# A change to a kernel

A Trainium2 kernel in Tile for eight cores. Each change is traced through the code before it is run; then its result is given, and at the end why.

## The inputs

From the reference program:

~~~python
kernel_name = 'mk_prb_d1_jaxref_r4_2c641e'
~~~

The reference program's inputs, by name, type and shape, before any split over the cores:

~~~text
L0_attn_x: bfloat16 [4, 2048, 256]
L0_attn_Wq: bfloat16 [256, 256]
L0_attn_bq: bfloat16 [256]
L0_attn_Wk: bfloat16 [256, 256]
L0_attn_bk: bfloat16 [256]
L0_attn_Wv: bfloat16 [256, 256]
L0_attn_bv: bfloat16 [256]
L0_ffn_g1: bfloat16 [256]
L0_ffn_Wq: bfloat16 [256, 256]
L0_ffn_Wdkv: bfloat16 [256, 128]
L0_ffn_Wuk: bfloat16 [128, 256]
L0_ffn_Wuv: bfloat16 [128, 256]
L0_ffn_Wo: bfloat16 [256, 256]
L0_ffn_g2: bfloat16 [256]
L0_ffn_gate_w: bfloat16 [256, 8]
L0_ffn_w1: bfloat16 [8, 256, 512]
L0_ffn_w2: bfloat16 [8, 512, 256]
~~~

## The kernel

This version passes the check below. Lines that stand in the diff are not repeated here, as marked.

~~~python
import contextlib
import ml_dtypes
import numpy as np
import concourse.bass as bass
from concourse import mybir
from concourse.kernels.custom_comms.mesh import tile_mesh_allgather_device
BF = mybir.dt.bfloat16
FP = mybir.dt.float32
HF = mybir.dt.float16
U32 = mybir.dt.uint32
ACT = mybir.ActivationFunctionType
OP = mybir.AluOpType
AX = mybir.AxisListType
CEN = 67.0
def input_shard_spec():
    return {"L0_attn_x": (("core_a", "core_b"), None, None)}
def _tables():
    r = np.arange(64)
    pm = np.zeros((2, 128, 64), np.float32)
    for h in range(2):
        pm[h, :64] = r[:, None] <= r[None, :]
        pm[h, 64:] = r[:, None] <= r[None, :] - (1 - h)
    pm = pm.astype(ml_dtypes.bfloat16)
    sm = np.zeros((2, 128, 2, 2, 64), np.float32)
    n = np.arange(128)
    for h in range(2):
        for kb in range(2):
            key = 64 * kb + r
            sm[h, :, kb, 0] = key[None, :] <= n[:, None]
            sm[h, :, kb, 1] = key[None, :] <= n[:, None] - (1 - h)
    sm = ((sm - 1.0) * 30000.0).reshape(2, 128, 256).astype(np.float16)
    p = np.arange(128)
    same = p[:, None] // 16 == p[None, :] // 16
    ch = np.zeros((128, 280), np.float16)
    ch[:, 0:128] = np.eye(128)
    ch[:, 128:256] = same
    ch[:, 256:272] = p[:, None] % 16 == np.arange(16)[None, :]
    ch[:, 272:280] = p[:, None] // 16 == np.arange(8)[None, :]
    cf = np.zeros((128, 9), np.float32)
    cf[16::32, 0] = 1.0
    cf[17::32, 0] = 1.0
    cf[:, 1:9] = np.arange(8)
    return pm, sm, ch, cf
class K:
    pass
def kernel(tc, ins, outs):
    nc = tc.nc
    out = outs[0]
    x = ins["L0_attn_x"]
    pm_np, sm_np, ch_np, cf_np = _tables()
    pid = nc.partition_id()
    h = pid % 2
    oh = 1 - h
    with contextlib.ExitStack() as es:
        cst = es.enter_context(tc.sbuf_pool(name="cst", bufs=1))
        per = es.enter_context(tc.sbuf_pool(name="per", bufs=1))
        wk = es.enter_context(tc.sbuf_pool(name="wk", bufs=2))
        lp = es.enter_context(tc.sbuf_pool(name="lp", bufs=1))
        ps_s = es.enter_context(tc.psum_pool(name="ps_s", bufs=2))
        ps_a = es.enter_context(tc.psum_pool(name="ps_a", bufs=1))
        ps_m = es.enter_context(tc.psum_pool(name="ps_m", bufs=3))
        dr = es.enter_context(tc.tile_pool(name="dr", bufs=1, space=bass.MemoryType.DRAM))
        def misc(shape, dt=FP):
            return ps_m.tile(shape, dt, name="m", tag="m")
        xv = x.rearrange("o (p n two) d -> n (o p) two d", n=128, two=2)
        xr = per.tile([128, 8, 256], BF, name="xr")
        xos = {}
        def load_x(G):
            xos[G] = wk.tile([128, 2, 256], BF, name="xo", tag="xo")
            for t_, e in ((xr[:, 2 * G:2 * G + 2], h), (xos[G][:], oh)):
                nc.sync.dma_start(out=t_, in_=xv[:, 2 * G:2 * G + 2, bass.ds(e, 1), :].rearrange("n p o d -> n p (o d)"))
        load_x(0)
        ch = cst.tile([128, 280], HF, name="ch")
        nc.scalar.dma_start(out=ch[:], in_=nc.inline_tensor(ch_np, name="c_ch")[:, :])
        ident, bt, delta, tsel = ch[:, 0:128], ch[:, 128:256], ch[:, 256:272], ch[:, 272:280]
        cf = cst.tile([128, 9], FP, name="cf")
        nc.scalar.dma_start(out=cf[:], in_=nc.inline_tensor(cf_np, name="c_cf")[:, :])
        kbias, iota8 = cf[:, 0:1], cf[:, 1:9]
        g1 = cst.tile([128, 2], BF, name="g1")
# ... lines 80 to 89 stand in the diff
        wuv = cst.tile([128, 256], BF, name="wuv")
        nc.scalar.dma_start(out=wuv[:], in_=ins["L0_ffn_Wuv"][:, :])
        pm = cst.tile([128, 64], BF, name="pm")
        pmd = nc.inline_tensor(pm_np, name="c_pm")
        nc.sync.dma_start(out=pm[:], in_=pmd[bass.ds(h, 1), :, :].rearrange("o p c -> (o p) c"))
        load_x(1)
        aw = {}
        ab = {}
        for s in "qkv":
            aw[s] = cst.tile([128, 2, 256], BF, name="aw" + s)
            nc.sync.dma_start(out=aw[s][:], in_=ins["L0_attn_W" + s].rearrange("(k p) d -> p k d", p=128))
            ab[s] = cst.tile([128, 2], BF, name="ab" + s)
            nc.sync.dma_start(out=ab[s][:], in_=ins["L0_attn_b" + s].rearrange("(k p) -> p k", p=128))
        wo = cst.tile([128, 2, 256], BF, name="wo")
        nc.sync.dma_start(out=wo[:], in_=ins["L0_ffn_Wo"].rearrange("(k p) d -> p k d", p=128))
        g2 = cst.tile([128, 2], BF, name="g2")
        nc.sync.dma_start(out=g2[:], in_=ins["L0_ffn_g2"].rearrange("(k p) -> p k", p=128))
        gw = cst.tile([128, 2, 8], BF, name="gw")
        nc.sync.dma_start(out=gw[:], in_=ins["L0_ffn_gate_w"].rearrange("(k p) d -> p k d", p=128))
        w1 = cst.tile([128, 8, 2, 512], BF, name="w1")
        w2 = cst.tile([128, 8, 4, 256], BF, name="w2")
        for e in range(8):
            nc.sync.dma_start(out=w1[:, e], in_=ins["L0_ffn_w1"][e].rearrange("(k p) d -> p k d", p=128))
            nc.sync.dma_start(out=w2[:, e], in_=ins["L0_ffn_w2"][e].rearrange("(k p) d -> p k d", p=128))
        neg = cst.tile([128, 8], FP, name="neg")
        nc.gpsimd.memset(neg[:], -0.5)
        wkp = cst.tile([128, 16, 32], BF, name="wkp")
        nc.vector.memset(wkp[:], 0.0)
        wqp = cst.tile([128, 2, 16, 32], BF, name="wqp")
        nc.gpsimd.memset(wqp[:], 0.0)
        amat = []
        for i in range(2):
            a = per.tile([128, 4, 4, 32], HF, name=f"amat{i}")
            nc.vector.memset(a[:], 0.0)
            nc.vector.memset(a[:, :, :, 17:18], -CEN)
# ... lines 125 to 132 stand in the diff
        nc.gpsimd.memset(va[:, :, :, 16:17], 1.0)
        g2f = cst.tile([128, 2], FP, name="g2f")
        nc.gpsimd.tensor_copy(g2f[:], g2[:])
# ... lines 136 to 162 stand in the diff
            mv = wk.tile([128, 4, 2], FP, name="mv", tag="mv")
            for i in range(4):
                st = wk.tile([128, 6], FP, name="st", tag="st")
                nc.vector.bn_stats(st[:], xs[i])
                nc.vector.bn_aggr(mv[:, i], st[:])
                if i % 2:
                    yield
            t = wk.tile([128, 2, 4], FP, name="t", tag="t")
            r = wk.tile([128, 2, 4], FP, name="r", tag="r")
            nb = wk.tile([128, 2, 4], FP, name="nb", tag="nb")
# ... lines 173 to 251 stand in the diff
        accs = {}
        def scores(G, s, ti, last, parts):
            ncol = sum(c for _, _, c in parts)
            ss = ps_s.tile([128, 2, 2, 256], FP, name="s", tag="s")
            pp = wk.tile([128, 2, 2, 256], BF, name="pp", tag="pp", bufs=4)
# ... lines 257 to 263 stand in the diff
            for kb, q0, c in parts:
                if kb >= 4 * G:
                    nc.gpsimd.tensor_tensor(out=pp[:, :, :, o:o + 64].rearrange("p a b c -> p (a b) c"), in0=pp[:, :, :, o:o + 64].rearrange("p a b c -> p (a b) c"), in1=pm[:, None, :].to_broadcast([128, 4, 64]), op=OP.mult)
                o += c
            return pp
        def values(G, s, ti, last, parts, pp):
            if ti == 0:
                acc = ps_a.tile([128, 2, 2, 2, 17], FP, name="acc", tag="acc")
                accs[0] = acc
                nc.tensor.matmul(acc[:].rearrange("p a b c d -> p (a b c d)"), lhsT=ident, rhs=zero[:], start=True, stop=False, skip_group_check=True)
            acc = accs[0]
            o = 0
            for kb, q0, c in parts:
                q = q0
                while q < 256:
                    qe = (q // 128 + 1) * 128
                    m = qe - q
                    for b in range(2):
                        for jj in range(2):
                            nc.tensor.matmul(acc[128 - m:128, q // 128, b, jj, :], lhsT=pp[:, b, jj, o + q - q0:o + qe - q0], rhs=va[:, kb, 4 * s + 2 * b + jj, :], start=False, stop=last, skip_group_check=True)
                    q = qe
                o += c
            if last:
                att = atts[G]
                rv = rl[:, G, s, :].rearrange("p (x j) -> p x j", x=2)
                av = acc[:].rearrange("p x b j d -> p x (b j) d")
                nc.vector.reciprocal(rv, av[:, :, :, 16])
                nc.vector.tensor_tensor(att[:, :, 64 * s:64 * s + 64].rearrange("p x (j d) -> p x j d", j=4), av[:, :, :, 0:16], rv.unsqueeze(3).to_broadcast([128, 2, 4, 16]), op=OP.mult)
        def flush(n):
            while len(pend) > n:
                values(*pend.pop(0))
        def mla(G):
            atts[G] = wk.tile([128, 2, 256], HF, name="att", tag="att", bufs=3)
            units = [[(kb, 0, 256)] for kb in range(4 * G)]
            units += [[(4 * G, 0, 256)], [(4 * G + 1, 64, 192), (4 * G + 3, 192, 64)], [(4 * G + 2, 128, 128)]]
            for s in range(4):
# ... lines 300 to 305 stand in the diff
        L = K()
        L.q8 = [lp.tile([128, 16, 32], HF, name=f"q8{i}") for i in range(2)]
        L.k8 = [lp.tile([128, 16, 32], HF, name=f"k8{i}") for i in range(2)]
        L.bds = [{s: lp.tile([128, 8, 16, 32], HF, name=f"bd{s}{i}") for s in "qkv"} for i in range(2)]
        L.dd = {s: dr.tile([256, 1024], HF, name="d" + s) for s in "qkv"}
        L.src = {s: L.dd[s][:].rearrange("(j d) t -> j d t" if s == "v" else "(i d) t -> d i t", d=16) for s in "qkv"}
        L.R = lp.tile([128, 16, 128], HF, name="R")
        def l0_clear():
            for i in range(2):
                for s in "qkv":
                    for t in range(0, 8, 2):
                        nc.gpsimd.memset(L.bds[i][s][:, t:t + 2].rearrange("p a b c -> p (a b c)").bitcast(FP), 0.0)
                        yield
        def l0_proj(G):
            xnT = wk.tile([128, 2, 256], HF, name="xnT", tag="xnT", bufs=1)
            pt = misc([128, 2, 2, 128], HF)
# ... lines 322 to 328 stand in the diff
                pq = misc([128, 2, 256])
# ... lines 330 to 336 stand in the diff
            for t in range(8):
                for s in "qkv":
                    src = L.src[s][:, :, 128 * t + 32 * qt:128 * t + 32 * qt + 32]
# ... lines 340 to 369 stand in the diff
            dn = misc([8, 512])
            nc.tensor.matmul(dn[:], lhsT=tselb[:], rhs=pt8[:].rearrange("p a b -> p (a b)"), start=True, stop=True)
# ... lines 372 to 384 stand in the diff
                pt = misc([128, 8, 128], HF)
                for i in range(8):
                    nc.tensor.transpose(pt[:, i, :], L.R[:, 8 * hh + i, :], ident)
                for i in range(8):
                    ii = 8 * hh + i
                    nc.vector.tensor_tensor(l0[:, :, 16 * ii:16 * ii + 16], pt[:, i, :].rearrange("p (t d) -> p t d", d=16), rd[:, ii, :].unsqueeze(2).to_broadcast([128, 8, 16]), op=OP.mult)
                    if i % 2:
                        yield
        ov = out.rearrange("b (p n two) d -> b n two p d", n=128, two=2)
        def moe(G):
# ... lines 395 to 456 stand in the diff
                for bb in range(2):
                    for m in range(4):
                        nc.tensor.matmul(py[:, bb, :], lhsT=hs[:, m, 128 * bb:128 * bb + 128], rhs=w2[:, e, m, :], start=(m == 0), stop=(m == 3))
                for bb in range(2):
                    nc.vector.scalar_tensor_tensor(out=ya[:, bb], in0=py[:, bb, :], scalar=comb[:, bb, e:e + 1], in1=ya[:, bb], op0=OP.mult, op1=OP.add)
            prev = None
            for e in range(8):
                hs = wk.tile([128, 4, 256], HF, name="hs", tag="hs")
                for m2 in range(2):
                    ph = misc([128, 2, 256])
                    for mm in range(2):
                        m = 2 * m2 + mm
                        for k in range(2):
                            nc.tensor.matmul(ph[:, mm], lhsT=w1[:, e, k, 128 * m:128 * m + 128], rhs=tT[:, k, :], start=(k == 0), stop=(k == 1))
                    th = wk.tile([128, 2, 256], HF, name="th", tag="th")
                    nc.scalar.activation(th[:], ph[:], ACT.Tanh, scale=0.5)
                    nc.vector.scalar_tensor_tensor(out=hs[:, 2 * m2:2 * m2 + 2, :], in0=th[:], scalar=1.0, in1=ph[:], op0=OP.add, op1=OP.mult)
                    yield
# ... lines 475 to 480 stand in the diff
            ev = wk.tile([128, 8, 512], BF, name="ev", tag="ev", bufs=1)
            tile_mesh_allgather_device(tc, ev[:], yo[:].rearrange("p a d -> p (a d)"), "R p f -> S p R f", replica_groups=[list(range(8))])
            for r in range(8):
                nc.sync.dma_start(out=ov[r // 2, :, r % 2, 2 * G:2 * G + 2, :], in_=ev[:, r, :].rearrange("q (p d) -> q p d", d=256))
        def run(*gens):
            for g in gens:
                for _ in g:
                    pass
        def chain(*gens):
            for g in gens:
                yield from g
        def drive(main, nmain, back, nback):
            done, i, live = 0, 0, True
            for _ in main:
                i += 1
                while live and done * nmain < i * nback:
                    live = next(back, 1) is None
                    done += 1
            while live:
# ... lines 500 to 515 stand in the diff
            while la or lb:
                if la and (not lb or i * nb <= j * na):
                    la = next(a, 1) is None
                    i += 1
                else:
                    lb = next(b, 1) is None
# ... lines 522 to 534 stand in the diff
~~~

## The check

Each version is built for the chip and then run in the instruction-level simulator with its race detector on. The run must end, and the outputs must be finite and agree with the reference within bounds. A version can fail by a data race, a semaphore race, a deadlock, NaN or inf, wrong values, a read of memory that it has not written, or a refusal by the build. The simulator fills memory that was never written with NaN and refuses most reads of bytes that still belong to an earlier tile. Tile gives a tile its slot at its first write; tiles of one tag take their slots in the order in which the code first writes them, while other ready work may be reordered; a deadlock over slots is found when the kernel is built. The race detector takes semaphore waits and drains, with what follows from them, as order. Queue order serves between TensorE's matmuls and transposes, except in the row-tile case below; on another engine it does not order a compute instruction's write after an earlier compute instruction's read, whatever the distance. It also counts as data races, when nothing orders them, two engines on one PSUM bank and 32-partition quadrant, reads included; two matmuls from different row tiles of one tiling mode into one bank and quadrant; and two Pool instructions in which different Q7 cores both read or both write the same 16 partitions, the cores being counted from each operand's start partition. A wait on an engine's compute instruction covers its earlier compute instructions. Most reads of SBUF or PSUM bytes last written under another tensor's name are refused, padding included.

## Change 1, to the kernel above

~~~diff
--- before.py
+++ after.py
@@ -80,10 +80,11 @@
         nc.scalar.dma_start(out=g1[:], in_=ins["L0_ffn_g1"].rearrange("(k p) -> p k", p=128))
         wd = cst.tile([128, 2, 128], BF, name="wd")
         nc.scalar.dma_start(out=wd[:], in_=ins["L0_ffn_Wdkv"].rearrange("(k p) d -> p k d", p=128))
-        wq = cst.tile([128, 2, 256], BF, name="wq")
-        nc.scalar.dma_start(out=wq[:], in_=ins["L0_ffn_Wq"].rearrange("(k p) d -> p k d", p=128))
-        wuk = cst.tile([128, 256], BF, name="wuk")
-        nc.scalar.dma_start(out=wuk[:], in_=ins["L0_ffn_Wuk"][:, :])
+        wtmp = wk.tile([128, 3, 256], BF, name="wtmp", tag="ev", bufs=1)
+        wq = wtmp[:, 0:2]
+        nc.scalar.dma_start(out=wq, in_=ins["L0_ffn_Wq"].rearrange("(k p) d -> p k d", p=128))
+        wuk = wtmp[:, 2]
+        nc.scalar.dma_start(out=wuk, in_=ins["L0_ffn_Wuk"][:, :])
         sm = cst.tile([128, 256], HF, name="sm")
         smd = nc.inline_tensor(sm_np, name="c_sm")
         nc.sync.dma_start(out=sm[:], in_=smd[bass.ds(h, 1), :, :].rearrange("o p c -> (o p) c"))
@@ -125,8 +126,8 @@
             amat.append(a)
         g1f = cst.tile([128, 2], FP, name="g1f")
         nc.vector.tensor_copy(g1f[:], g1[:])
-        nc.vector.tensor_copy(wkp[:, :, 0:16], wuk[:].rearrange("p (h d) -> p h d", d=16))
-        nc.gpsimd.tensor_copy(wqp[:, :, :, 0:16], wq[:].rearrange("p k (h d) -> p k h d", d=16))
+        nc.vector.tensor_copy(wkp[:, :, 0:16], wuk.rearrange("p (h d) -> p h d", d=16))
+        nc.gpsimd.tensor_copy(wqp[:, :, :, 0:16], wq.rearrange("p k (h d) -> p k h d", d=16))
         zero = cst.tile([128, 136], HF, name="zero")
         nc.gpsimd.memset(zero[:], 0.0)
         va = per.tile([128, 16, 16, 17], HF, name="va")
@@ -136,27 +137,32 @@
         abf = cst.tile([128, 3, 2], FP, name="abf")
         for i, s in enumerate("qkv"):
             nc.gpsimd.tensor_copy(abf[:, i, :], ab[s][:])
+        abq = cst.tile([128, 2], FP, name="abq")
+        nc.gpsimd.tensor_scalar(abq[:], abf[:, 0, :], 0.25, None, op0=OP.mult)
         btb = cst.tile([128, 128], BF, name="btb")
         nc.gpsimd.tensor_copy(btb[:], bt)
         tselb = cst.tile([128, 8], BF, name="tselb")
         nc.gpsimd.tensor_copy(tselb[:], tsel)
         xn = per.tile([128, 8, 256], HF, name="xn")
         kT = per.tile([128, 4, 16, 128], HF, name="kT")
-        qz = [per.tile([128, 2, 4, 256], HF, name=f"qz{i}") for i in range(3)]
-        for i in range(3):
-            nc.gpsimd.memset(qz[i][:], 0.0)
-        def setup(G):
-            ev = [0]
-            def evac(out, in_, scale=None, bias=None):
-                ev[0] += 1
-                if G == 0 and ev[0] % 2 == 0:
+        qz = [per.tile([128, 4, 4, 256], HF, name=f"qz{i}") for i in range(2)]
+        for i in range(2):
+            (nc.vector if i == 0 else nc.gpsimd).memset(qz[i][:].rearrange("p a b c -> p (a b c)").bitcast(FP), 0.0)
+        S = [K() for _ in range(4)]
+        def evac(eng, out, in_, scale=None, bias=None):
+            if eng == "a":
+                if scale is None and bias is None:
+                    nc.scalar.copy(out, in_)
+                else:
                     nc.scalar.activation(out, in_, ACT.Identity, bias=0.0 if bias is None else bias, scale=1.0 if scale is None else scale)
-                elif scale is not None:
-                    nc.vector.tensor_scalar(out, in_, scale, None, op0=OP.mult)
-                elif bias is not None:
-                    nc.vector.tensor_scalar(out, in_, bias, None, op0=OP.add)
-                else:
-                    nc.vector.tensor_copy(out, in_)
+            elif scale is not None:
+                nc.vector.tensor_scalar(out, in_, scale, None, op0=OP.mult)
+            elif bias is not None:
+                nc.vector.tensor_scalar(out, in_, bias, None, op0=OP.add)
+            else:
+                nc.vector.tensor_copy(out, in_)
+        def norm(G):
+            o = S[G]
             if G in (1, 2):
                 load_x(G + 1)
             xs = [xr[:, 2 * G], xr[:, 2 * G + 1], xos[G][:, 0], xos[G][:, 1]]
@@ -173,79 +179,94 @@
             nc.vector.tensor_scalar(t[:, 0], mv[:, :, 1], 1.0 + 1e-6, 1e-11, op0=OP.mult, op1=OP.add)
             nc.vector.tensor_scalar(t[:, 1], mv[:, :, 1], 1e-5, None, op0=OP.add)
             nc.gpsimd.tensor_tensor(out=r[:].rearrange("p a b -> p (a b)"), in0=t[:].rearrange("p a b -> p (a b)"), in1=neg[:], op=OP.pow)
+            yield
             for a in range(2):
                 nc.vector.scalar_tensor_tensor(out=nb[:, a], in0=mv[:, :, 0], scalar=-1.0, in1=r[:, a], op0=OP.mult, op1=OP.mult)
+            us = []
+            for i in range(4):
+                u = wk.tile([128, 256], HF, name="u", tag="u", bufs=4)
+                eng = nc.gpsimd if (G or i == 3) else nc.vector
+                eng.tensor_scalar(u[:], xs[i], r[:, 0, i:i + 1], nb[:, 0, i:i + 1], op0=OP.mult, op1=OP.add)
+                us.append(u)
+            for p in range(2):
+                nc.gpsimd.tensor_scalar(xn[:, 2 * G + p], xr[:, 2 * G + p, :], r[:, 1, p:p + 1], nb[:, 1, p:p + 1], op0=OP.mult, op1=OP.add)
+            yield
+            yield
             pt = misc([128, 2, 4, 128], HF)
             for i in range(4):
-                u = wk.tile([128, 256], HF, name="u", tag="u", bufs=4)
-                (nc.vector if G == 0 else nc.gpsimd).tensor_scalar(u[:], xs[i], r[:, 0, i:i + 1], nb[:, 0, i:i + 1], op0=OP.mult, op1=OP.add)
                 for k in range(2):
-                    nc.tensor.transpose(pt[:, k, i, :], u[:, 128 * k:128 * k + 128], ident)
-            hT = wk.tile([128, 2, 512], HF, name="hT", tag="hT", bufs=1)
+                    nc.tensor.transpose(pt[:, k, i, :], us[i][:, 128 * k:128 * k + 128], ident)
+            o.hT = wk.tile([128, 2, 512], HF, name="hT", tag="hT", bufs=1)
             for k in range(2):
-                evac(hT[:, k], pt[:, k].rearrange("p a b -> p (a b)"), scale=g1f[:, k:k + 1])
-            yield
-            cT = wk.tile([128, 4, 2, 64], HF, name="cT", tag="cT")
+                evac("da"[k], o.hT[:, k], pt[:, k].rearrange("p a b -> p (a b)"), scale=g1f[:, k:k + 1])
+            yield
+        def setup(G):
+            hT = S[G].hT
+            cT = wk.tile([128, 4, 2, 64], HF, name="cT", tag="cT", bufs=1)
+            qT = wk.tile([128, 4, 256], HF, name="qT", tag="qT", bufs=1)
             pc = misc([128, 512])
             for k in range(2):
                 nc.tensor.matmul(pc[:], lhsT=wd[:, k, :], rhs=hT[:, k], start=(k == 0), stop=(k == 1))
-            evac(cT[:].rearrange("p a o c -> p o a c"), pc[:].rearrange("p (o a c) -> p o a c", o=2, c=64))
-            yield
-            qT = wk.tile([128, 4, 256], HF, name="qT", tag="qT", bufs=1)
+            evac("d", cT[:].rearrange("p a o c -> p o a c"), pc[:].rearrange("p (o a c) -> p o a c", o=2, c=64))
             for g2_ in range(2):
                 pq = misc([128, 2, 256])
                 for gg in range(2):
                     g = 2 * g2_ + gg
                     for k in range(2):
                         nc.tensor.matmul(pq[:, gg], lhsT=wqp[:, k, 4 * g:4 * g + 4, :].rearrange("p a c -> p (a c)"), rhs=hT[:, k, 0:256], start=(k == 0), stop=(k == 1))
-                evac(qT[:, 2 * g2_:2 * g2_ + 2, :], pq[:], scale=0.25)
+                evac("ad"[g2_], qT[:, 2 * g2_:2 * g2_ + 2, :], pq[:], scale=0.25)
                 yield
             for g in range(4):
                 pk = misc([128, 512])
                 nc.tensor.matmul(pk[:], lhsT=wkp[:, 4 * g:4 * g + 4, :].rearrange("p a c -> p (a c)"), rhs=cT[:].rearrange("p a o c -> p (a o c)"), start=True, stop=True)
-                evac(kT[:, g, 4 * G:4 * G + 4, :].rearrange("p a c -> p (a c)"), pk[:], bias=kbias)
-                yield
-            for p in (2 * G, 2 * G + 1):
+                evac("ad"[g % 2], kT[:, g, 4 * G:4 * G + 4, :].rearrange("p a c -> p (a c)"), pk[:], bias=kbias)
+                yield
+            def sample(p, j):
                 a = amat[p % 2]
-                for j in range(4):
-                    best = None
-                    nk = 2 if p == 0 else 1
-                    for kb in range(nk):
-                        ss = misc([128, 4, 128])
-                        if p == 0:
-                            nc.tensor.matmul(ss[:], lhsT=ident, rhs=sm[:, None, 128 * kb:128 * kb + 128].to_broadcast([128, 4, 128]), start=True, stop=False, skip_group_check=True)
-                        for g in range(4):
-                            nc.tensor.matmul(ss[:, g], lhsT=qT[32 * j:32 * j + 18, g, 128 * (p % 2):128 * (p % 2) + 128], rhs=kT[32 * j:32 * j + 18, g, kb, :], start=(p != 0), stop=True, skip_group_check=True)
-                        if nk == 1:
-                            nc.vector.tensor_reduce(out=a[:, :, j, 16], in_=ss[:], axis=AX.X, op=OP.max, negate=True)
+                best = None
+                for kb in range(2 if p == 0 else 1):
+                    ss = misc([128, 4, 128])
+                    if p == 0:
+                        nc.tensor.matmul(ss[:], lhsT=ident, rhs=sm[:, None, 128 * kb:128 * kb + 128].to_broadcast([128, 4, 128]), start=True, stop=False, skip_group_check=True)
+                    for g in range(4):
+                        nc.tensor.matmul(ss[:, g], lhsT=qT[32 * j:32 * j + 18, g, 128 * (p % 2):128 * (p % 2) + 128], rhs=kT[32 * j:32 * j + 18, g, kb, :], start=(p != 0), stop=True, skip_group_check=True)
+                    if p:
+                        nc.vector.tensor_reduce(out=a[:, :, j, 16], in_=ss[:], axis=AX.X, op=OP.max, negate=True)
+                    else:
+                        rm = wk.tile([128, 4], FP, name="rm", tag="rm", bufs=4)
+                        nc.vector.tensor_reduce(out=rm[:], in_=ss[:], axis=AX.X, op=OP.max, negate=True)
+                        if best is None:
+                            best = rm
                         else:
-                            rm = wk.tile([128, 4], FP, name="rm", tag="rm", bufs=4)
-                            nc.vector.tensor_reduce(out=rm[:], in_=ss[:], axis=AX.X, op=OP.max, negate=True)
-                            if best is None:
-                                best = rm
-                            else:
-                                nc.vector.tensor_tensor(a[:, :, j, 16], best[:], rm[:], op=OP.min)
-                    yield
+                            nc.vector.tensor_tensor(a[:, :, j, 16], best[:], rm[:], op=OP.min)
+            def augment(p):
                 pa = misc([128, 4, 128])
                 for g in range(4):
-                    nc.tensor.matmul(pa[:, g, :], lhsT=a[:, g].rearrange("p a c -> p (a c)"), rhs=ident, start=True, stop=True)
+                    nc.tensor.matmul(pa[:, g, :], lhsT=amat[p % 2][:, g].rearrange("p a c -> p (a c)"), rhs=ident, start=True, stop=True)
                 qp = qT[:, :, 128 * (p % 2):128 * (p % 2) + 128]
                 nc.vector.tensor_tensor(qp, qp, pa[:], op=OP.add)
-                yield
-            for j in range(4):
-                nc.sync.dma_start(out=qz[G % 3][32 * j:32 * j + 32, j % 2], in_=qT[32 * j:32 * j + 32])
-            yield
-            for k2 in range(2):
+            def value(k2):
                 pv = misc([128, 2, 256])
                 for kk in range(2):
                     nc.tensor.matmul(pv[:, kk], lhsT=cT[:, 2 * k2 + kk].rearrange("p o c -> p (o c)"), rhs=wuv[:], start=True, stop=True)
                 kb = 4 * G + 2 * k2
-                evac(va[:, kb:kb + 2, :, 0:16], pv[:].rearrange("p k (h d) -> p k h d", d=16))
-                yield
-            for p in range(2):
-                nc.gpsimd.tensor_scalar(xn[:, 2 * G + p], xr[:, 2 * G + p, :], r[:, 1, p:p + 1], nb[:, 1, p:p + 1], op0=OP.mult, op1=OP.add)
-            yield
-            yield from l0_proj(G)
+                evac("a", va[:, kb:kb + 2, :, 0:16], pv[:].rearrange("p k (h d) -> p k h d", d=16))
+            for j in range(4):
+                sample(2 * G, j)
+                yield
+            value(0)
+            yield
+            for j in range(4):
+                sample(2 * G + 1, j)
+                if j == 0:
+                    augment(2 * G)
+                yield
+            value(1)
+            yield
+            augment(2 * G + 1)
+            for j in range(4):
+                nc.sync.dma_start(out=qz[G % 2][32 * j:32 * j + 32, j], in_=qT[32 * j:32 * j + 32])
+            yield
         rl = per.tile([128, 4, 4, 8], FP, name="rl")
         atts = {}
         pend = []
@@ -257,7 +278,8 @@
             o = 0
             for kb, q0, c in parts:
                 for b in range(2):
-                    nc.tensor.matmul(ss[:, b, :, o:o + c], lhsT=kT[64 * b:64 * b + 64, s, kb, :], rhs=qz[G % 3][64 * b:64 * b + 64, :, s, q0:256], start=True, stop=True, skip_group_check=True)
+                    w = slice(64 * b, 64 * b + 64) if G == 3 else slice(0, 128)
+                    nc.tensor.matmul(ss[:, b, :, o:o + c], lhsT=kT[w, s, kb, :], rhs=qz[G % 2][w, 2 * b:2 * b + 2, s, q0:256], start=True, stop=True, skip_group_check=True)
                 o += c
             nc.scalar.activation(pp[:, :, :, :ncol], ss[:, :, :, :ncol], ACT.Exp)
             o = 0
@@ -300,6 +322,7 @@
                 for ti, parts in enumerate(units):
                     a = (G, s, ti, ti == len(units) - 1, parts)
                     pend.append(a + (scores(*a),))
+                    yield
                     flush(2)
                     yield
         l0 = per.tile([128, 8, 256], HF, name="l0")
@@ -322,7 +345,8 @@
             for ii in range(2):
                 for k in range(2):
                     nc.tensor.transpose(pt[:, k, ii, :], xn[:, 2 * G + ii, 128 * k:128 * k + 128], ident)
-            nc.vector.tensor_copy(xnT[:], pt[:].rearrange("p k a b -> p k (a b)"))
+            evac("a", xnT[:], pt[:].rearrange("p k a b -> p k (a b)"))
+            yield
             yield
             for i, s in enumerate("qkv"):
                 sb = wk.tile([128, 2, 256], HF, name="sb", tag="sb")
@@ -330,7 +354,10 @@
                 for m in range(2):
                     for k in range(2):
                         nc.tensor.matmul(pq[:, m], lhsT=aw[s][:, k, 128 * m:128 * m + 128], rhs=xnT[:, k], start=(k == 0), stop=(k == 1))
-                    nc.vector.tensor_scalar(sb[:, m], pq[:, m], abf[:, i, m:m + 1], 0.25 if s == "q" else 1.0, op0=OP.add, op1=OP.mult)
+                    if m == 0:
+                        nc.vector.tensor_scalar(sb[:, m], pq[:, m], abf[:, i, m:m + 1], 0.25 if s == "q" else 1.0, op0=OP.add, op1=OP.mult)
+                    else:
+                        nc.scalar.activation(sb[:, m], pq[:, m], ACT.Identity, bias=(abq if s == "q" else abf[:, i])[:, m:m + 1], scale=0.25 if s == "q" else 1.0)
                 nc.sync.dma_start(out=L.dd[s][:].rearrange("(m p) t -> p m t", p=128)[:, :, 256 * G:256 * G + 256], in_=sb[:])
                 yield
         def l0_fetch(qt):
@@ -340,30 +367,31 @@
                     nc.sync.dma_start(out=L.bds[qt % 2][s][16 * t:16 * t + 16, t], in_=src)
                     if s != "v":
                         nc.sync.dma_start(out=(L.q8 if s == "q" else L.k8)[qt % 2][16 * t:16 * t + 16], in_=src)
-        def l0_quarter(qt):
-            bds, q8, k8 = L.bds[qt % 2], L.q8[qt % 2], L.k8[qt % 2]
-            def block(s, gi):
-                return bds[s][:, :, :, gi].rearrange("p a b -> p (a b)")
-            def sweep(o, w, r, **kw):
-                for gi in range(32):
-                    nc.tensor.matmul(o[:, gi, :], lhsT=block(w, gi), rhs=r(gi), stop=True, skip_group_check=True, **kw)
-                    if gi % 8 == 7:
-                        yield
+        Q = [K() for _ in range(4)]
+        def sweep(qt, o, s, r, **kw):
+            for gi in range(32):
+                nc.tensor.matmul(o[:, gi, :], lhsT=L.bds[qt % 2][s][:, :, :, gi].rearrange("p a b -> p (a b)"), rhs=r(gi), stop=True, skip_group_check=True, **kw)
+                if gi % 8 == 7:
+                    yield
+        def l0_max(qt):
             s8 = misc([128, 32, 16])
-            yield from sweep(s8, "q", lambda gi: k8[:, :, gi], start=True)
+            yield from sweep(qt, s8, "q", lambda gi: L.k8[qt % 2][:, :, gi], start=True)
             nm = wk.tile([128, 32], FP, name="nm", tag="nm")
             nc.vector.tensor_reduce(out=nm[:], in_=s8[:], axis=AX.X, op=OP.max, negate=True)
-            md = wk.tile([128, 32, 16], HF, name="md", tag="md")
-            nc.vector.tensor_tensor(md[:], nm[:].unsqueeze(2).to_broadcast([128, 32, 16]), delta[:, None, :].to_broadcast([128, 32, 16]), op=OP.mult)
-            yield
+            Q[qt].md = wk.tile([128, 32, 16], HF, name="md", tag="md")
+            nc.vector.tensor_tensor(Q[qt].md[:], nm[:].unsqueeze(2).to_broadcast([128, 32, 16]), delta[:, None, :].to_broadcast([128, 32, 16]), op=OP.mult)
+            yield
+        def l0_exp(qt):
             st8 = misc([128, 32, 16])
-            nc.tensor.matmul(st8[:].rearrange("p a b -> p (a b)"), lhsT=bt, rhs=md[:].rearrange("p a b -> p (a b)"), start=True, stop=False, skip_group_check=True)
-            yield from sweep(st8, "k", lambda gi: q8[:, :, gi], start=False)
-            pt8 = wk.tile([128, 32, 16], BF, name="pt8", tag="pt8")
-            nc.scalar.activation(pt8[:], st8[:], ACT.Exp)
-            yield
+            nc.tensor.matmul(st8[:].rearrange("p a b -> p (a b)"), lhsT=bt, rhs=Q[qt].md[:].rearrange("p a b -> p (a b)"), start=True, stop=False, skip_group_check=True)
+            yield from sweep(qt, st8, "k", lambda gi: L.q8[qt % 2][:, :, gi], start=False)
+            Q[qt].pt8 = wk.tile([128, 32, 16], BF, name="pt8", tag="pt8")
+            nc.scalar.activation(Q[qt].pt8[:], st8[:], ACT.Exp)
+            yield
+        def l0_out(qt):
+            pt8 = Q[qt].pt8
             o8 = misc([128, 32, 16])
-            yield from sweep(o8, "v", lambda gi: pt8[:, gi, :], start=True)
+            yield from sweep(qt, o8, "v", lambda gi: pt8[:, gi, :], start=True)
             nc.vector.tensor_copy(L.R[:, :, 32 * qt:32 * qt + 32].rearrange("p i g -> p g i"), o8[:])
             if qt % 2 == 0:
                 L.dn = wk.tile([8, 16, 64], HF, name="dn", tag="hT", bufs=1)
@@ -372,13 +400,13 @@
             o = 32 * (qt % 2)
             nc.scalar.copy(L.dn[:, :, o:o + 32].rearrange("p i g -> p g i"), dn[:].rearrange("p (g i) -> p g i", i=16))
             yield
-            if qt % 2:
-                h0 = 32 * (qt - 1)
-                pd = misc([128, 16, 8], HF)
-                for i in range(16):
-                    nc.tensor.transpose(pd[h0:h0 + 64, i, :], L.dn[:, i, :], ident[0:8, 0:8])
-                nc.vector.reciprocal(rd[h0:h0 + 64], pd[h0:h0 + 64])
-                yield
+        def l0_recip(qt):
+            h0 = 32 * (qt - 1)
+            pd = misc([128, 16, 8], HF)
+            for i in range(16):
+                nc.tensor.transpose(pd[h0:h0 + 64, i, :], L.dn[:, i, :], ident[0:8, 0:8])
+            nc.vector.reciprocal(rd[h0:h0 + 64], pd[h0:h0 + 64])
+            yield
         rd = per.tile([128, 16, 8], FP, name="rd")
         def l0_finish():
             for hh in range(2):
@@ -395,62 +423,78 @@
             att = atts[G]
             tT = wk.tile([128, 2, 256], HF, name="tT", tag="tT")
             ya = wk.tile([128, 2, 256], FP, name="ya", tag="ya")
-            yo = wk.tile([128, 2, 256], BF, name="yo", tag="yo")
+            yo = wk.tile([128, 2, 256], BF, name="yo", tag="yo", bufs=1)
             comb = wk.tile([128, 2, 8], FP, name="comb", tag="comb")
+            aTs, x2s, rqs, u2s = [], [], [], []
             for bb in range(2):
-                p = 2 * G + bb
                 pt = misc([128, 2, 128], HF)
                 for k in range(2):
                     nc.tensor.transpose(pt[:, k, :], att[:, bb, 128 * k:128 * k + 128], ident)
                 aT = wk.tile([128, 2, 128], HF, name="aT", tag="aT")
-                nc.vector.tensor_copy(aT[:], pt[:])
-                yield
+                evac("da"[bb], aT[:], pt[:])
+                aTs.append(aT)
+            yield
+            for bb in range(2):
+                p = 2 * G + bb
                 pw = misc([128, 256])
                 for k in range(2):
-                    nc.tensor.matmul(pw[:], lhsT=aT[:, k, :], rhs=wo[:, k, :], start=(k == 0), stop=(k == 1))
+                    nc.tensor.matmul(pw[:], lhsT=aTs[bb][:, k, :], rhs=wo[:, k, :], start=(k == 0), stop=(k == 1))
                 x2 = wk.tile([128, 256], FP, name="x2", tag="x2")
                 nc.vector.tensor_tensor(x2[:], pw[:], xn[:, p], op=OP.add)
+                x2s.append(x2)
+            yield
+            ms = wk.tile([128, 2], FP, name="ms", tag="ms")
+            rq = wk.tile([128, 2], FP, name="rq", tag="rq")
+            mv = wk.tile([128, 2, 2], FP, name="mv2", tag="mv2")
+            for bb in range(2):
                 st = wk.tile([128, 6], FP, name="st2", tag="st2")
-                mv = wk.tile([128, 2], FP, name="mv2", tag="mv2")
-                nc.vector.bn_stats(st[:], x2[:])
-                nc.vector.bn_aggr(mv[:], st[:])
-                ms = wk.tile([128, 1], FP, name="ms", tag="ms")
-                rq = wk.tile([128, 1], FP, name="rq", tag="rq")
-                nc.vector.tensor_tensor(ms[:], mv[:, 0:1], mv[:, 0:1], op=OP.mult)
-                nc.vector.scalar_tensor_tensor(out=ms[:], in0=ms[:], scalar=1e-6, in1=mv[:, 1:2], op0=OP.add, op1=OP.add)
-                yield
-                nc.gpsimd.tensor_tensor(out=rq[:], in0=ms[:], in1=neg[:, 0:1], op=OP.pow)
+                nc.vector.bn_stats(st[:], x2s[bb][:])
+                nc.vector.bn_aggr(mv[:, bb], st[:])
+            nc.vector.tensor_tensor(ms[:], mv[:, :, 0], mv[:, :, 0], op=OP.mult)
+            nc.vector.scalar_tensor_tensor(out=ms[:], in0=ms[:], scalar=1e-6, in1=mv[:, :, 1], op0=OP.add, op1=OP.add)
+            nc.gpsimd.tensor_tensor(out=rq[:], in0=ms[:], in1=neg[:, 0:2], op=OP.pow)
+            for bb in range(2):
+                nc.gpsimd.tensor_tensor(out=ya[:, bb], in0=x2s[bb][:], in1=xr[:, 2 * G + bb, :], op=OP.add)
+            yield
+            yield
+            for bb in range(2):
                 u2 = wk.tile([128, 256], HF, name="u2", tag="u2")
-                nc.vector.tensor_scalar(u2[:], x2[:], rq[:], None, op0=OP.mult)
-                pt2 = misc([128, 2, 128], HF)
+                nc.vector.tensor_scalar(u2[:], x2s[bb][:], rq[:, bb:bb + 1], None, op0=OP.mult)
+                u2s.append(u2)
+            yield
+            pt2 = misc([128, 2, 2, 128], HF)
+            for bb in range(2):
                 for k in range(2):
-                    nc.tensor.transpose(pt2[:, k, :], u2[:, 128 * k:128 * k + 128], ident)
-                for k in range(2):
-                    nc.vector.tensor_scalar(tT[:, k, 128 * bb:128 * bb + 128], pt2[:, k, :], g2f[:, k:k + 1], None, op0=OP.mult)
-                yield
-                pl = misc([128, 8])
-                for k in range(2):
-                    nc.tensor.matmul(pl[:], lhsT=tT[:, k, 128 * bb:128 * bb + 128], rhs=gw[:, k, :], start=(k == 0), stop=(k == 1))
-                lg = wk.tile([128, 8], FP, name="lg", tag="lg")
+                    nc.tensor.transpose(pt2[:, k, bb, :], u2s[bb][:, 128 * k:128 * k + 128], ident)
+            for k in range(2):
+                evac("ad"[k], tT[:, k, :], pt2[:, k].rearrange("p a b -> p (a b)"), scale=g2f[:, k:k + 1])
+            yield
+            def route():
+                pl = misc([128, 2, 8])
+                for bb in range(2):
+                    for k in range(2):
+                        nc.tensor.matmul(pl[:, bb], lhsT=tT[:, k, 128 * bb:128 * bb + 128], rhs=gw[:, k, :], start=(k == 0), stop=(k == 1))
+                lg = wk.tile([128, 2, 8], FP, name="lg", tag="lg")
                 nc.vector.tensor_copy(lg[:], pl[:])
-                mx = wk.tile([128, 8], FP, name="mx", tag="mx")
-                nc.vector.max(mx[:], lg[:])
-                ix = wk.tile([128, 8], U32, name="ix", tag="ix")
-                nc.vector.max_index(ix[:], mx[:], lg[:])
-                yield
-                ixf = wk.tile([128, 2], FP, name="ixf", tag="ixf")
-                nc.vector.tensor_copy(ixf[:], ix[:, 0:2])
-                e2 = wk.tile([128, 4], FP, name="e2", tag="e2")
-                nc.vector.tensor_tensor(e2[:, 0:1], mx[:, 1:2], mx[:, 0:1], op=OP.subtract)
-                nc.scalar.activation(e2[:, 0:1], e2[:, 0:1], ACT.Exp)
-                nc.vector.tensor_scalar(e2[:, 1:2], e2[:, 0:1], 2.0, 2.0, op0=OP.mult, op1=OP.add)
-                nc.vector.reciprocal(e2[:, 2:3], e2[:, 1:2])
-                nc.vector.tensor_tensor(e2[:, 3:4], e2[:, 0:1], e2[:, 2:3], op=OP.mult)
+                mx = wk.tile([128, 2, 8], FP, name="mx", tag="mx")
+                ix = wk.tile([128, 2, 8], U32, name="ix", tag="ix")
+                for bb in range(2):
+                    nc.vector.max(mx[:, bb], lg[:, bb])
+                    nc.vector.max_index(ix[:, bb], mx[:, bb], lg[:, bb])
+                ixf = wk.tile([128, 2, 2], FP, name="ixf", tag="ixf")
+                nc.vector.tensor_copy(ixf[:], ix[:, :, 0:2])
+                e2 = wk.tile([128, 4, 2], FP, name="e2", tag="e2")
+                nc.vector.tensor_tensor(e2[:, 0], mx[:, :, 1], mx[:, :, 0], op=OP.subtract)
+                nc.scalar.activation(e2[:, 0], e2[:, 0], ACT.Exp)
+                yield
+                nc.vector.tensor_scalar(e2[:, 1], e2[:, 0], 2.0, 2.0, op0=OP.mult, op1=OP.add)
+                nc.vector.reciprocal(e2[:, 2], e2[:, 1])
+                nc.vector.tensor_tensor(e2[:, 3], e2[:, 0], e2[:, 2], op=OP.mult)
                 cb = wk.tile([128, 2, 8], FP, name="cb", tag="cb")
-                for r in range(2):
-                    nc.vector.tensor_scalar(cb[:, r], iota8, ixf[:, r:r + 1], e2[:, 2 + r:3 + r], op0=OP.is_equal, op1=OP.mult)
-                nc.vector.tensor_tensor(comb[:, bb], cb[:, 0], cb[:, 1], op=OP.add)
-                nc.gpsimd.tensor_tensor(out=ya[:, bb], in0=x2[:], in1=xr[:, p, :], op=OP.add)
+                for bb in range(2):
+                    for r in range(2):
+                        nc.vector.tensor_scalar(cb[:, r], iota8, ixf[:, bb, r:r + 1], e2[:, 2 + r, bb:bb + 1], op0=OP.is_equal, op1=OP.mult)
+                    nc.vector.tensor_tensor(comb[:, bb], cb[:, 0], cb[:, 1], op=OP.add)
                 yield
             def down(e, hs):
                 py = misc([128, 2, 256])
@@ -475,6 +519,8 @@
                 if prev is not None:
                     down(*prev)
                     yield
+                else:
+                    yield from route()
                 prev = (e, hs)
             down(*prev)
             nc.vector.tensor_tensor(yo[:], ya[:], l0[:, 2 * G:2 * G + 2], op=OP.add)
@@ -500,16 +546,16 @@
                 live = next(back, 1) is None
                 done += 1
             print("steps", i, nmain, done, nback)
-        def l0_all():
-            l0_fetch(0)
-            l0_fetch(1)
-            yield
-            for qt in range(4):
-                yield from l0_quarter(qt)
-                if qt < 2:
-                    l0_fetch(qt + 2)
-                    yield
-            yield from l0_finish()
+        def pause(n):
+            for _ in range(n):
+                yield
+        def l0_half(a):
+            for f in (l0_max, l0_exp, l0_out):
+                for qt in (a, a + 1):
+                    yield from f(qt)
+                    if f is l0_out and a == 0:
+                        l0_fetch(qt + 2)
+            yield from l0_recip(a + 1)
         def mix(a, na, b, nb):
             i = j = 0
             la = lb = True
@@ -522,13 +568,18 @@
                     j += 1
                 yield
             print("mix", i, na, j, nb)
+        def late():
+            l0_fetch(0)
+            l0_fetch(1)
+            yield
         ET = mybir.EngineType
-        run(setup(0))
+        run(norm(0))
         with tc.manual_schedule(engines={ET.PE, ET.Activation, ET.DVE, ET.Pool}):
-            drive(mla(0), 12, setup(1), 29)
-            drive(mla(1), 28, chain(l0_clear(), setup(2), setup(3)), 81)
-            drive(mla(2), 44, mix(l0_all(), 75, moe(0), 34), 109)
+            run(mix(setup(0), 18, norm(1), 7))
+            drive(mla(0), 24, mix(chain(l0_proj(0), setup(1), l0_proj(1)), 28, norm(2), 7), 36)
+            drive(mla(1), 56, mix(chain(setup(2), l0_proj(2), setup(3), l0_proj(3), late()), 46, chain(norm(3), l0_clear()), 31), 78)
+            drive(mla(2), 88, mix(chain(l0_half(0), pause(10), l0_half(2), l0_finish()), 81, moe(0), 32), 114)
             flush(0)
-            drive(mla(3), 60, chain(moe(1), moe(2)), 67)
+            drive(mla(3), 120, chain(moe(1), moe(2)), 63)
             flush(0)
             run(moe(3))
~~~

### Trace

1. Hunks in order.
 - Line 80: `wq` and `wuk` become slices of `wtmp`, a `wk` tile with `tag="ev"`, `bufs=1`.
 - Line 125: the two copies read those slices.
 - Line 137: `abq` is added; `qz` goes from three tiles [2,4,256] (`G % 3`) to two tiles [4,4,256] (`G % 2`); `evac` names its engine; `norm(G)` is split from `setup(G)`.
 - Line 173: `hT` lives in `S[G]`; `cT` has one buffer; the sampling is rearranged; the `qz` DMAs come last.
 - Line 257: scores contract 128 rows, or 64 when G is 3.
 - Line 300: one more `yield` per unit.
 - Lines 322-400: `l0_proj` shares work with ACT; `l0_quarter` is split into `l0_max`, `l0_exp`, `l0_out` and `l0_recip`.
 - Lines 395-475: `moe` handles two blocks together; `yo` has one buffer; `route()` is added.
 - Lines 500-534: a new interleaving.

2. Can `wtmp` share a slot with the gathered `ev`? Two DMAs write all three parts; `wkp` and `wqp` read them in the preamble. `ev` is first written in `moe(0)`, far later. Its 8192 B slot holds 1536 B. Closed.

3. SBUF space, in bytes per partition, padded to 32.
 - - `cst`: `w1`+`w2` 32768, `aw` 3072, `wqp` 2048, `wkp` 1024, `wo` 1024, the rest 3200, in all 43136.
 - `per`: `xr` 4096, `amat` 2048, `va` 8704, `xn` 4096, `kT` 16384, `qz` 16384, `l0` 4096, `rl` and `rd` 1024, in all 56832.
 - `lp`: `bds` 49152, `q8`/`k8` 4096, `R` 4096, in all 57344.
 - `wk`: `ev` 8192, `pp` 8192, `ya` 4096, `hs` 4096, `att` 3072, ten tags of 2048 (`xo`, `u`, `hT`, `qT`, `sb`, `md`, `pt8`, `tT`, `x2`, `th`) 20480, five of 1024 (`cT`, `xnT`, `yo`, `aT`, `u2`) 5120, small tiles 1728, in all 54976.
 The total is 212288. The Trainium skill's SBUF page leaves about 208 KiB, about 212,800, so about 500 B remain. Any SBUF inside the collective helper is not printed. PSUM is 4+1+3 = 8 banks. It fits by what is printed.

4. Are the wider scores right? For G below 3, `kT[0:128, s, kb]` meets `qz[...][0:128, 2b:2b+2, s, q0:256]`. Slot j carries data only in rows 32j to 32j+31; the memsets leave zeros elsewhere, so the other three heads add zero. `kT` is written on all 128 rows. For G = 3, rows 64b to 64b+63 contain slots 2b and 2b+1. These are two row tiles, but `ss[:, b]` is 2*256*4 = 2048 B, so each has its own bank. Closed.

5. Does `norm` overwrite a live `hT` (one buffer)? `norm` writes it in its call 6 of 7. Beside `setup(0)` that comes when i*7 > 5*18, so i = 13, and `setup(0)` last reads `hT` in call 2. `norm(2)` writes at i = 21, where `setup(1)` used calls 6 and 7. `norm(3)` writes at i = 8, after `setup(2)` call 2. Closed.

6. Are the `bds` cleared before `late()` fetches? `setup` has 2+4+4+1+4+1+1 = 17 yields and `l0_proj` has 5, so `late` starts in call 45 of the first stream. With i = 44, 44*31 = 1364 <= j*46 needs j = 30. Calls 7 to 30 of the second stream hold the 2*3*4 = 24 memsets. All are emitted. Closed.

7. Can two `qz` buffers serve four groups? The writer is `nc.sync.dma_start(out=qz[G % 2][32 * j:32 * j + 32, j], ...)`, the reader `rhs=qz[G % 2][w, 2 * b:2 * b + 2, s, q0:256]` in `scores`. `setup(1)` writes `qz[1]` beside `mla(0)`, which reads `qz[0]`. `setup(2)` writes `qz[0]` beside `mla(1)`, when the scores of `mla(0)` are all emitted. `setup(3)` writes `qz[1]`, and it too is in the back stream of `mla(1)`, the reader of `qz[1]`. The old `% 3` sent that write to `qz[0]`.

8. Where does that write fall? The DMAs sit in the 17th call of `setup(3)`, call 17+5+17 = 39 of the chain. In `mix`, with i = 38, 38*31 = 1178 <= j*46 needs j = 26, so it is `mix` call 38+26+1 = 65. `drive` makes call 65 (done = 64) when 64*56 = 3584 < i*78, which first holds at i = 46.

9. What has `mla(1)` still to do? Group 1 has 4+3 = 7 units per s, 28 in all, two steps each. Step 46 ends unit 23. Units 22 to 28 belong to s = 3, so units 24 to 28 call `scores` after the write: kb 2, kb 3, and the three units on kb 4 to 7. Tile's dependencies follow the traced order: the DMA waits for unit 23's reads, and unit 24 waits for the DMA. There is no race; units 24 to 28 read group 3's queries.

10. Is the result visible? Heads 12 to 15 of group 1 combine kb 0 and 1 weighted by their own queries with kb 2 to 7 weighted by other queries under other maxima, in one `acc`. The normalised sums feed `att`, `wo`, `x2` and the router of `moe(1)`. Each query brings its own `-max` and `-CEN` rows, and the sum keeps its kb 0 part, so the values should stay finite.

11. Remaining places. `moe` now takes two `misc` tiles in a step while `s8` is open. In the mix of `l0_half(0)` with `moe(0)`, `moe` calls 1 and 2 fall inside `s8`'s sweep, four tiles beside it on three slots. With slots from a free pool the other two circulate, since each is evacuated in its own step; a strict rotation would deadlock. The language describes a free pool. Two engines on one bank, as in `evac("da"[k], ...)`, are serialised by Tile. `md` and `pt8` have two buffers for two quarters. `route()` fills `comb` before the first `down`. These close.

12. Weighing. The `qz[1]` overwrite follows from the emitted order on every schedule and is properly synchronised, so it shows as numbers rather than as a race. The slot question in step 11 is only possible. The forecast is finite wrong values, from group 1's last head group.

Verdict before the run: it gives wrong values (chance of passing: 7 in 100).

### Result

The version read memory that it had not written, or went out of bounds.

~~~text
concourse.bass_interp.WorkerFailure: Worker process crashed during simulation: 1 (exit code 1), 2 (exit code 1), 3 (exit code 1), 4 (exit code 1), 5 (exit code 1), 6 (exit code 1), 7 (exit code 1), 8 (exit code 1)
Worker 1 raised RuntimeError: Attempt to read data for sbuf tensor l0_223 (id: 46) accessed memory that's partially uninitialized
(The other workers' errors are in this exception's `raised`, and on stderr.)
~~~

## Trying a fix

The message says that a read of `l0` met bytes never written. `moe(0)` reads `l0[:, 0:2]` in its last call, 32. `l0_half(0)`, `pause(10)`, `l0_half(2)` and `l0_finish` give 31+10+31+8 yields, so the last writes, `ii` 14 and 15, fall in call 80. `mix` makes call 32 once i*32 > 31*81 = 2511, at i = 79, one call too early: columns 224 to 255 are unwritten. The new `mix` line set this off. A repair must finish those writes first; `pause(8)` moves them to call 78 and leaves the interleaving before the pause unchanged. The overwrite of steps 7 to 9 is the same kind of slip, hidden by this stop: group 3's queries must reach `qz[1]` only after `mla(1)`. A third buffer would not fit.

~~~diff
--- before.py
+++ after.py
@@ -201,4 +201,7 @@
                 evac("da"[k], o.hT[:, k], pt[:, k].rearrange("p a b -> p (a b)"), scale=g1f[:, k:k + 1])
             yield
+        def load_q(G):
+            for j in range(4):
+                nc.sync.dma_start(out=qz[G % 2][32 * j:32 * j + 32, j], in_=S[G].qT[32 * j:32 * j + 32])
         def setup(G):
             hT = S[G].hT
@@ -265,6 +268,7 @@
             yield
             augment(2 * G + 1)
-            for j in range(4):
-                nc.sync.dma_start(out=qz[G % 2][32 * j:32 * j + 32, j], in_=qT[32 * j:32 * j + 32])
+            S[G].qT = qT
+            if G < 3:
+                load_q(G)
             yield
         rl = per.tile([128, 4, 4, 8], FP, name="rl")
@@ -579,5 +583,6 @@
             drive(mla(0), 24, mix(chain(l0_proj(0), setup(1), l0_proj(1)), 28, norm(2), 7), 36)
             drive(mla(1), 56, mix(chain(setup(2), l0_proj(2), setup(3), l0_proj(3), late()), 46, chain(norm(3), l0_clear()), 31), 78)
-            drive(mla(2), 88, mix(chain(l0_half(0), pause(10), l0_half(2), l0_finish()), 81, moe(0), 32), 114)
+            load_q(3)
+            drive(mla(2), 88, mix(chain(l0_half(0), pause(8), l0_half(2), l0_finish()), 81, moe(0), 32), 112)
             flush(0)
             drive(mla(3), 120, chain(moe(1), moe(2)), 63)
~~~

With `pause(8)` all 79 calls of the first stream precede call 32 of `moe(0)`, so `l0` is whole when read. `load_q(3)` is traced after the last score of `mla(1)` and before `mla(3)`; the single `qT` buffer is not rewritten after `setup(3)`, and no space is added. The margin in `mix` is one call. The shifted second half opens one sweep tile beside one expert tile at a time. A further fault hidden by the early stop is the main risk. Chance of passing: 80 in 100.

The patched version passed the check.

The run confirms that the two repairs together pass; no run tested either alone, and the patched version was not run on a chip. `pause(8)` cures the early read of `l0`, with a margin of one call that rests on hand counts. `load_q(3)` follows from the code but is not separately proven. Given up are two steps of the pause and the overlap of group 3's `qz` DMAs with `mla(1)`. The weight 114 became 112, so the interleaving before the pause is unchanged only inside `mix`: its calls shift slightly against the steps of `mla(2)`. The weight 81 stayed, although the first stream now makes 79 calls, and lowering it to 79 would undo the repair: with 79, call 32 of `moe(0)` would come at i = 77, since 77 * 32 = 2464 > 31 * 79 = 2449, before call 78 writes the last strips.

## Why change 1 failed

The deciding rule comes from the code and Tile's traced dependencies: a read emitted before a write does not wait for it. Both are VectorE instructions under `manual_schedule`, so the order is fixed. Before the change the count protected these lines: in `mix(l0_all(), 75, moe(0), 34)` the read came after i = 73, since 73 * 34 = 2482 > 33 * 75 = 2475, and call 73 emits the last strips.

A chip would be harmed: group 0's output would add whatever those bytes of `l0` held before (not run).

The trace in hindsight. No step visited the read of `l0` in `moe`. Step 11 examined the very mix of `l0_half(0)` with `moe(0)`, but only for `misc` slots, and closed with "These close". Steps 5, 6 and 8 applied the `mix` arithmetic elsewhere; it was not applied here.

Steps 7 to 9 recount correctly, and the patched version mends that overwrite too. Its wrong values were not seen in a run, and a comparison of outputs could only come after the simulator's refusal, so step 12's forecast of finite wrong values as the first failure was wrong.

To carry over. When a change alters the yields or weights of two interleaved generators, compute, for every tile that one writes and the other reads, in which calls the last write and the first read are emitted. The write of the bytes that are read must come first, and a write that reuses them must come after the last read of the old contents.
